# A change to a kernel

A Trainium2 kernel in Tile for eight cores. Each change is traced through the code before it is run; then its result is given, and at the end why.

## The inputs

From the reference program:

~~~python
kernel_name = 'mk_prb_d2_jaxref_r4_730af6'
~~~

The reference program's inputs, by name, type and shape, before any split over the cores:

~~~text
L0_attn_x: bfloat16 [1, 4096, 256]
L0_attn_W_q: bfloat16 [256, 256]
L0_attn_W_k: bfloat16 [256, 256]
L0_attn_W_v: bfloat16 [256, 256]
L0_attn_W_g: bfloat16 [256, 256]
L0_attn_W_o: bfloat16 [256, 256]
L0_attn_log_decay: bfloat16 [256]
L0_ffn_expert_sel: bfloat16 [16, 256]
L0_ffn_keys: bfloat16 [16, 256, 128]
L0_ffn_values: bfloat16 [16, 128, 256]
L1_attn_Wg: bfloat16 [4, 256, 256]
L1_attn_bg: bfloat16 [4, 256]
L1_attn_Wv: bfloat16 [4, 256, 256]
L1_attn_bv: bfloat16 [4, 256]
L1_attn_Wd: bfloat16 [4, 256, 256]
L1_attn_bd: bfloat16 [4, 256]
L1_attn_gate_W: bfloat16 [256, 4]
L1_ffn_gate_w: bfloat16 [8, 256]
L1_ffn_gate_b: bfloat16 [8]
L1_ffn_expert_bias: bfloat16 [8]
L1_ffn_w1: bfloat16 [8, 256, 1024]
L1_ffn_b1: bfloat16 [8, 1024]
L1_ffn_w2: bfloat16 [8, 1024, 256]
L1_ffn_b2: bfloat16 [8, 256]
~~~

## The kernel

This version passes the check below.

~~~python
from contextlib import ExitStack
import concourse.bass as bass
import concourse.tile as tile
from concourse import mybir
from concourse.libnrt import PhysicalAddress
from concourse.replica_groups import get_dma_mask_from_physical, logical_to_physical_core_id
BF = mybir.dt.bfloat16
F32 = mybir.dt.float32
F16 = mybir.dt.float16
I32 = mybir.dt.int32
A = mybir.AluOpType
ACT = mybir.ActivationFunctionType
AX = mybir.AxisListType
NT = 4
NB = 15
NS = NB * 64
PAIRS = [(0, 1), (2, 3), (4, 8), (5, 9), (6, 10), (7, 11), (12, 13), (14,)]
PAIR_LO = [(0, 3, 128, 0), (3, 3, 64, 320), (6, 2, 128, 768)]
PAIR_HI = [(0, 2, 128, 0), (2, 4, 64, 448), (6, 2, 128, 768)]
GROUPS = [list(range(8))]
def input_shard_spec():
    return {"L0_attn_x": (None, ("core_a", "core_b", "hbm"), None)}
def kernel(tc, ins, outs):
    nc = tc.nc
    ins = {k: v[:] for k, v in ins.items()}
    out = outs[0]
    x_in = ins["L0_attn_x"]
    pid = nc.vector.partition_id()
    with ExitStack() as st:
        cp = st.enter_context(tc.sbuf_pool(name="const", bufs=1))
        wp = st.enter_context(tc.sbuf_pool(name="work", bufs=1))
        sp = st.enter_context(tc.sbuf_pool(name="stream", bufs=3))
        zp = st.enter_context(tc.sbuf_pool(name="zs", bufs=4))
        dp = st.enter_context(tc.tile_pool(name="dram", bufs=1, space=bass.MemoryType.DRAM))
        pm = st.enter_context(tc.psum_pool(name="pm", bufs=4))
        pa = st.enter_context(tc.psum_pool(name="pa", bufs=1))
        ps = st.enter_context(tc.psum_pool(name="ps", bufs=2))
        def sb(shape, dt, name, pool=wp, tag=None):
            return pool.tile(shape, dt, name=name, tag=tag or name)
        def mm(o, l, r, start, stop):
            return nc.tensor.matmul(o, l, r, start=start, stop=stop, skip_group_check=True)
        def after(later, earlier):
            tc.add_manual_dep(later.ins, earlier.ins.name, mybir.DependencyInfo(mybir.DependencyClass.NoSync, mybir.DependencyReason.DATA), reason="queue order")
        x = sb([128, NT, 256], BF, "x")
        xr = x_in[0].rearrange("(j p) d -> p j d", p=128)
        nc.sync.dma_start(out=x[:, 0:2], in_=xr[:, 0:2])
        nc.scalar.dma_start(out=x[:, 2:4], in_=xr[:, 2:4])
        W5 = sb([128, 5, 2, 256], BF, "W5", cp)
        w5 = {}
        for i, n in enumerate(("q", "k", "g", "v", "o")):
            src = ins["L0_attn_W_" + n]
            w5[n] = W5[:, i]
            nc.sync.dma_start(out=w5[n], in_=src.rearrange("(o p) d -> p o d", p=128) if n == "o" else src.rearrange("(p o) d -> p o d", o=2))
        sm24 = sb([24, 256], BF, "sm24", cp)
        nc.scalar.dma_start(out=sm24[0:16, :], in_=ins["L0_ffn_expert_sel"])
        nc.scalar.dma_start(out=sm24[16:24, :], in_=ins["L1_ffn_gate_w"])
        ld = sb([128, 1], BF, "ld", cp)
        nc.scalar.dma_start(out=ld[:], in_=ins["L0_attn_log_decay"][0:1].partition_broadcast(128))
        keys = sb([128, 16, 2, 128], BF, "keys", tag="T4a")
        for q in range(2):
            nc.sync.dma_start(out=keys[:, q * 8:(q + 1) * 8], in_=ins["L0_ffn_keys"][q * 8:(q + 1) * 8].rearrange("e (p k) h -> p e k h", k=2))
        vals = sb([128, 16, 256], BF, "vals", tag="T4b")
        nc.sync.dma_start(out=vals[:], in_=ins["L0_ffn_values"].rearrange("e h v -> h e v"))
        ones = sb([128, 128], BF, "ones", cp)
        nc.vector.memset(ones[:], 1.0)
        mhalf = sb([128, NT], F32, "mhalf", cp)
        nc.vector.memset(mhalf[:], -0.5)
        warm = sb([128, 1], F32, "warm", cp)
        nc.scalar.activation(out=warm[:], in_=mhalf[:, 0:1], func=ACT.Sigmoid)
        pw = ps.tile([128, 4, 128], F32, name="pt")
        for i in range(8):
            mm(pw[:], ones[:], ones[:].unsqueeze(1).broadcast_to([128, 4, 128]), start=True, stop=True)
        ident = sb([128, 128], BF, "ident", cp)
        nc.gpsimd.affine_select(out=ident[:], in_=ones[:], pattern=[[1, 128]], compare_op=A.is_equal, fill=0.0, base=0, channel_multiplier=-1)
        class LN:
            def __init__(self, src, name):
                self.src = src
                self.xn = sb([128, NT, 256], BF, name + "xn")
                self.xT = sb([128, 2, 512], BF, name + "xT")
                self.mv = sb([128, NT, 2], F32, name + "mv")
                self.rs = sb([128, NT], F32, name + "rs")
            def stats(self, js):
                for j in js:
                    st6 = sp.tile([128, 6], F32, name="st6")
                    nc.vector.bn_stats(out=st6[:], in_=self.src[:, j])
                    nc.vector.bn_aggr(out=self.mv[:, j], in_=st6[:])
                s = slice(js[0], js[-1] + 1)
                nc.vector.tensor_scalar(out=self.rs[:, s], in0=self.mv[:, s, 1], scalar1=1e-5, scalar2=None, op0=A.add)
                nc.gpsimd.tensor_tensor(out=self.rs[:, s], in0=self.rs[:, s], in1=mhalf[:, s], op=A.pow)
            def norm(self, js, copy):
                for j in js:
                    nc.vector.tensor_scalar(out=self.xn[:, j], in0=self.src[:, j], scalar1=self.mv[:, j, 0:1], scalar2=self.rs[:, j:j + 1], op0=A.subtract, op1=A.mult)
                n = len(js)
                ptt = ps.tile([128, 2, n, 128], BF, name="pt")
                for i, j in enumerate(js):
                    for k in range(2):
                        nc.tensor.transpose(ptt[:, k, i], self.xn[:, j, k::2], ident[:])
                return copy(out=self.xT[:, :, js[0] * 128:(js[-1] + 1) * 128], in_=ptt[:].rearrange("p k j t -> p k (j t)"))
        smT = sb([128, 2, 24], BF, "smT", cp)
        pt = ps.tile([128, 2, 24], BF, name="pt")
        for k in range(2):
            nc.tensor.transpose(pt[:, k], sm24[:, k::2], ident[0:24, 0:24])
        nc.scalar.copy(out=smT[:], in_=pt[:])
        Msb = sb([128, 2, 256], BF, "Msb", cp)
        pM = pm.tile([128, 2, 256], F32, name="mm")
        for d1 in range(2):
            for o in range(2):
                mm(pM[:, d1], w5["q"][:, o, d1::2], w5["k"][:, o], start=(d1 == 0 and o == 0), stop=(d1 == 1 and o == 1))
        nc.scalar.copy(out=Msb[:], in_=pM[:])
        ln1 = LN(x, "a")
        for js in ((0, 1), (2, 3)):
            ln1.stats(js)
        ln1.norm((0, 1), nc.scalar.copy)
        last_x = ln1.norm((2, 3), nc.vector.tensor_copy)
        xT = ln1.xT
        wT = {}
        for n in ("v", "g", "o"):
            t = sb([128, 2, 256], BF, "wT_" + n, cp)
            pt = ps.tile([128, 2, 256], BF, name="pt")
            for o in range(2):
                for k in range(2):
                    nc.tensor.transpose(pt[:, k, o * 128:(o + 1) * 128], w5[n][:, o, k::2], ident[:])
            (nc.scalar.copy if n == "g" else nc.vector.tensor_copy)(out=t[:], in_=pt[:])
            wT[n] = t
        m01 = sb([128, 128], BF, "m01", cp)
        nc.gpsimd.affine_select(out=m01[:], in_=ones[:], pattern=[[1, 128]], compare_op=A.is_ge, fill=0.0, base=0, channel_multiplier=-1)
        nc.gpsimd.affine_select(out=m01[:], in_=m01[:], pattern=[[-32, 4], [0, 32]], compare_op=A.is_ge, fill=0.0, base=0, channel_multiplier=1)
        dec = sb([128, 1], F32, "dec", cp)
        nc.scalar.activation(out=dec[:], in_=ld[:], func=ACT.Sigmoid)
        dmask = sb([128, 128], F32, "dmask", cp)
        dstep = sb([128, 128], F32, "dstep", cp)
        ds_ = nc.vector.tensor_scalar(out=dstep[:], in0=m01[:], scalar1=dec[:], scalar2=None, op0=A.mult)
        after(ds_, last_x)
        nc.vector.tensor_tensor_scan(out=dmask[:], data0=dstep[:], data1=ident[:], initial=0.0, op0=A.mult, op1=A.add)
        U = sb([128, 128], BF, "U", cp)
        nc.gpsimd.affine_select(out=U[:], in_=ones[:], pattern=[[1, 128]], compare_op=A.is_ge, fill=0.0, base=-1, channel_multiplier=-1)
        def iota(shape, dt, name, pattern, base, cm):
            t = sb(shape, dt, name, cp)
            nc.gpsimd.iota(t[:], pattern=pattern, base=base, channel_multiplier=cm, allow_small_or_imprecise_dtypes=True)
            return t
        iot = iota([128, NS], F16, "iot", [[1, NS]], 0, 0)
        k64 = iota([128, 7], F32, "k64", [[64, 7]], 64, 0)
        e64 = iota([128, 8], F32, "e64", [[64, 8]], 0, 0)
        sidx = sb([128, 8], F32, "sidx", cp)
        sid2 = sb([128, 8], F32, "sid2", cp)
        for t, runs in ((sidx, PAIR_LO), (sid2, PAIR_HI)):
            for lo, n, step, base in runs:
                nc.gpsimd.iota(t[:, lo:lo + n], pattern=[[step, n]], base=base, channel_multiplier=1, allow_small_or_imprecise_dtypes=True)
        nc.gpsimd.tensor_copy(out=sidx[64:128], in_=sid2[64:128])
        bidx = iota([128, 8], F32, "bidx", [[1, 8]], 0, 0)
        rsel = sb([128, 8, 9], BF, "rsel", cp)
        nc.gpsimd.affine_select(out=rsel[:], in_=ones[:, 0:72].rearrange("p (r i) -> p r i", i=9), pattern=[[1, 8], [-1, 9]], compare_op=A.is_equal, fill=0.0, base=0, channel_multiplier=0)
        rev = iota([128, 8], F32, "rev", [[-1, 8]], 8, 0)
        id16 = sb([128, 128], F16, "id16", cp)
        nc.gpsimd.tensor_copy(out=id16[:], in_=ident[:])
        f8 = sb([64, 8], F32, "f8", cp)
        f8_ = nc.vector.tensor_reduce(out=f8[:], in_=ident[0:64, 0:64].rearrange("p (e f) -> p f e", e=8), axis=AX.X, op=A.add)
        e8 = sb([64, 8], F32, "e8", cp)
        e8_ = nc.vector.tensor_reduce(out=e8[:], in_=ident[0:64, 0:64].rearrange("p (e f) -> p e f", e=8), axis=AX.X, op=A.add)
        nc.vector.tensor_tensor(out=e8[:], in0=e8[:], in1=bidx[0:64], op=A.mult)
        after(f8_, ds_)
        after(e8_, f8_)
        mysel = sb([128, 9], BF, "mysel", cp)
        my_ = nc.vector.tensor_copy(out=mysel[:], in_=rsel[:].rearrange("p r i -> p (r i)")[:, bass.ds(pid * 9, 9)])
        after(my_, e8_)
        pdv = sb([64, 1], F32, "pdv", cp)
        nc.vector.tensor_reduce(out=pdv[:], in_=e8[:], axis=AX.X, op=A.add)
        b24 = sb([24, 128], BF, "b24", cp)
        for i, n in enumerate(("bg", "bv", "bd")):
            nc.gpsimd.dma_start(out=b24[i * 8:(i + 1) * 8, :], in_=ins["L1_attn_" + n].rearrange("m (h p) -> (m h) p", p=128))
        b1n = sb([64, 128], BF, "b1n", cp)
        nc.gpsimd.dma_start(out=b1n[:], in_=ins["L1_ffn_b1"].rearrange("e (f p) -> (e f) p", p=128))
        b2 = sb([8, 256], BF, "b2", cp)
        nc.gpsimd.dma_start(out=b2[:], in_=ins["L1_ffn_b2"])
        gW = sb([128, 2, 4], BF, "gW", cp)
        nc.gpsimd.dma_start(out=gW[:], in_=ins["L1_attn_gate_W"].rearrange("(p k) m -> p k m", k=2))
        gb = sb([1, 2, 8], BF, "gb", cp)
        nc.gpsimd.dma_start(out=gb[:, 0], in_=ins["L1_ffn_gate_b"].unsqueeze(0))
        nc.gpsimd.dma_start(out=gb[:, 1], in_=ins["L1_ffn_expert_bias"].unsqueeze(0))
        bT = sb([128, 88], F32, "bT", cp)
        r1 = sb([128, NT, 256], F32, "r1")
        for j in range(NT):
            nc.gpsimd.tensor_scalar(out=r1[:, j], in0=x[:, j], scalar1=ln1.mv[:, j, 0:1], scalar2=ln1.rs[:, j:j + 1], op0=A.subtract, op1=A.mult)
            nc.gpsimd.tensor_tensor(out=r1[:, j], in0=r1[:, j], in1=x[:, j], op=A.add)
        selT = sb([16, 512], BF, "selT")
        p = pm.tile([128, 512], F32, name="mm")
        for k in range(2):
            mm(p[0:16, :], smT[:, k, 0:16], xT[:, k], start=(k == 0), stop=(k == 1))
        nc.scalar.activation(out=selT[:], in_=p[0:16, :], func=ACT.Sigmoid)
        wa = {}
        for n in ("Wg", "Wv", "Wd"):
            wa[n] = sb([128, 4, 2, 256], BF, "a" + n, cp)
        def load_wa(m2, names=("Wg", "Wv", "Wd")):
            return [nc.sync.dma_start(out=wa[n][:, m2 * 2:m2 * 2 + 2], in_=ins["L1_attn_" + n][m2 * 2:m2 * 2 + 2].rearrange("m (p k) e -> p m k e", k=2)) for n in names]
        selb = [sb([128, 8, 512], BF, f"selb{i}", tag=("T10", "S0")[i]) for i in range(2)]
        sel_d = dp.tile([16, 512], BF, name="sel_d")
        load_wa(0, ("Wg",))
        nc.sync.dma_start(out=sel_d[:], in_=selT[:])
        for q in range(4):
            last_sel = nc.sync.dma_start(out=selb[q // 2][:, q % 2 * 4:q % 2 * 4 + 4], in_=sel_d[q * 4:(q + 1) * 4, :].flatten().partition_broadcast(128))
        def after_sel(d):
            after(d, last_sel)
        for d in load_wa(0, ("Wv", "Wd")) + load_wa(1):
            after_sel(d)
        w1 = sb([128, 8, 2, 1024], BF, "w1", cp)
        w2 = sb([128, 8, 8, 256], BF, "w2", cp)
        for e in range(0, 8, 2):
            after_sel(nc.sync.dma_start(out=w1[:, e:e + 2], in_=ins["L1_ffn_w1"][e:e + 2].rearrange("e (p k) f -> p e k f", k=2)))
            after_sel(nc.sync.dma_start(out=w2[:, e:e + 2], in_=ins["L1_ffn_w2"][e:e + 2].rearrange("e (f p) d -> p e f d", p=128)))
        YT = sb([128, 2, 512], BF, "YT")
        gate = sb([128, 2, 512], BF, "gate")
        for o in range(2):
            p = pm.tile([128, 512], F32, name="mm")
            for k in range(2):
                mm(p[:], Msb[:, k, o::2], xT[:, k], start=(k == 0), stop=(k == 1))
            (nc.vector.tensor_copy if o else nc.scalar.copy)(out=YT[:, o], in_=p[:])
        V = sb([128, NT, 256], BF, "V")
        for j2 in range(2):
            p = pm.tile([128, 2, 256], F32, name="mm")
            for j in range(2):
                for k in range(2):
                    jj = j2 * 2 + j
                    mm(p[:, j], xT[:, k, jj * 128:(jj + 1) * 128], wT["v"][:, k], start=(j == 0 and k == 0), stop=(j == 1 and k == 1))
            nc.vector.tensor_copy(out=V[:, j2 * 2:j2 * 2 + 2], in_=p[:])
        for o in range(2):
            p = pm.tile([128, 512], F32, name="mm")
            for k in range(2):
                mm(p[:], wT["g"][:, k, o * 128:(o + 1) * 128], xT[:, k], start=(k == 0), stop=(k == 1))
            nc.scalar.activation(out=gate[:, o], in_=p[:], func=ACT.Sigmoid)
        ST = sb([128, NT, 128], BF, "ST")
        p = pm.tile([128, NT, 128], F32, name="mm")
        for j in range(NT):
            for k in range(2):
                mm(p[:, j], xT[:, k, j * 128:(j + 1) * 128], YT[:, k, j * 128:(j + 1) * 128], start=(j == 0 and k == 0), stop=(j == NT - 1 and k == 1))
        nc.vector.tensor_tensor(out=ST[:], in0=p[:], in1=dmask[:].unsqueeze(1).broadcast_to([128, NT, 128]), op=A.mult)
        gO = sb([128, 2, 512], BF, "gO")
        for o in range(2):
            p = pm.tile([128, NT, 128], F32, name="mm")
            for j in range(NT):
                mm(p[:, j], V[:, j, o * 128:(o + 1) * 128], ST[:, j], start=(j == 0), stop=(j == NT - 1))
            nc.vector.tensor_tensor(out=gO[:, o], in0=p[:].rearrange("p j t -> p (j t)"), in1=gate[:, o], op=A.mult)
        acc = [pa.tile([128, 2, 256], F32, name=f"acc{i}") for i in range(2)]
        scT = sb([128, 16, 512], BF, "scT", tag="T2")
        x1 = sb([128, NT, 256], F32, "x1")
        ln2 = LN(x1, "b")
        xT2 = ln2.xT
        def scores(hf):
            ts = slice(hf * 256, hf * 256 + 256)
            for e2 in range(8):
                p = pm.tile([128, 2, 256], F32, name="mm")
                for i in range(2):
                    for k in range(2):
                        mm(p[:, i], keys[:, e2 * 2 + i, k], xT[:, k, ts], start=(i == 0 and k == 0), stop=(i == 1 and k == 1))
                o = scT[:, e2 * 2:e2 * 2 + 2, ts]
                sl = selb[e2 // 4][:, e2 % 4 * 2:e2 % 4 * 2 + 2, ts]
                if e2 % 2 or (hf == 0 and e2 < 4):
                    nc.scalar.activation(out=o, in_=p[:], func=ACT.Relu)
                    nc.vector.tensor_tensor(out=o, in0=o, in1=sl, op=A.mult)
                else:
                    nc.vector.scalar_tensor_tensor(out=o, in0=p[:], scalar=0.0, in1=sl, op0=A.max, op1=A.mult)
        def val(j):
            for o in range(2):
                mm(acc[j // 2][:, j % 2], gO[:, o, j * 128:(j + 1) * 128], wT["o"][:, o], start=(j % 2 == 0 and o == 0), stop=False)
            for e in range(16):
                last = mm(acc[j // 2][:, j % 2], scT[:, e, j * 128:(j + 1) * 128], vals[:, e], start=False, stop=(e == 15))
            return last
        def resid(j):
            nc.vector.tensor_tensor(out=x1[:, j], in0=acc[j // 2][:, j % 2], in1=r1[:, j], op=A.add)
        def ln2_of(j):
            resid(j)
            ln2.stats((j,))
            ln2.norm((j,), nc.scalar.copy)
        scores(0)
        for j in range(2):
            v_ = val(j)
            if j == 0:
                first_val = v_
            ln2_of(j)
        pt = ps.tile([128, 88], BF, name="pt")
        btr = nc.tensor.transpose(pt[:, 0:24], b24[:], ident[0:24, 0:24])
        after(btr, first_val)
        nc.tensor.transpose(pt[:, 24:88], b1n[:], ident[0:64, 0:64])
        nc.scalar.copy(out=bT[:], in_=pt[:])
        scores(1)
        for j in range(2, 4):
            val(j)
            ln2_of(j)
        xn2 = ln2.xn
        lg = sb([128, NT, 12], F32, "lg")
        p = pa.tile([128, NT, 12], F32, name="plg", tag="acc0")
        for j in range(NT):
            for k in range(2):
                mm(p[:, j, 0:8], xT2[:, k, j * 128:(j + 1) * 128], smT[:, k, 16:24], start=(j == 0 and k == 0), stop=False)
                mm(p[:, j, 8:12], xT2[:, k, j * 128:(j + 1) * 128], gW[:, k], start=False, stop=False)
            for i in range(2):
                mm(p[:, j, 0:8], ones[0:1, :], gb[:, i], start=False, stop=(j == NT - 1 and i == 1))
        nc.vector.tensor_copy(out=lg[:], in_=p[:])
        def top1(v, n, name):
            mx = sb([128, NT], F32, name + "mx")
            c = sb([128, NT, n], F32, name + "c")
            m2 = sb([128, NT], F32, name + "m2")
            hot = sb([128, NT, n], BF if n == 8 else F32, name + "h")
            def b(t):
                return t[:].unsqueeze(2).broadcast_to([128, NT, n])
            nc.vector.tensor_reduce(out=mx[:], in_=v, axis=AX.X, op=A.max)
            nc.vector.tensor_tensor(out=c[:], in0=v, in1=b(mx), op=A.is_equal)
            nc.vector.tensor_tensor(out=c[:], in0=c[:], in1=rev[:, 8 - n:8].unsqueeze(1).broadcast_to([128, NT, n]), op=A.mult)
            nc.vector.tensor_reduce(out=m2[:], in_=c[:], axis=AX.X, op=A.max)
            nc.vector.tensor_tensor(out=hot[:], in0=c[:], in1=b(m2), op=A.is_equal)
            return mx, hot
        _, oh = top1(lg[:, :, 0:8], 8, "oh")
        pr = pa.tile([128, NT + 1, 8], F32, name="prk", tag="acc1")
        seq = []
        for j in range(NT):
            seq += [(j, ones, i) for i in range(j)] + [(j, U, j)]
        seq += [(NT, ones, i) for i in range(NT)]
        for n, (j, l, i) in enumerate(seq):
            mm(pr[:, j], l[:], oh[:, i], start=(n == 0), stop=(n == len(seq) - 1))
        rk = sb([128, NT + 1, 8], F32, "rk")
        nc.vector.tensor_copy(out=rk[:], in_=pr[:])
        ge = sb([128, 8, 7], F32, "ge")
        nc.vector.tensor_tensor(out=ge[:], in0=rk[:, NT].unsqueeze(2).broadcast_to([128, 8, 7]), in1=k64[:].unsqueeze(1).broadcast_to([128, 8, 7]), op=A.is_gt)
        ob = sb([128, 8], F32, "ob")
        nc.vector.tensor_reduce(out=ob[:], in_=ge[:], axis=AX.X, op=A.add)
        oi = sb([128, 8], F32, "oi")
        nc.vector.tensor_tensor_scan(out=oi[:], data0=ob[:], data1=ob[:], initial=0.0, op0=A.add, op1=A.bypass)
        le = sb([64, 7, 8], F32, "le")
        nc.vector.tensor_tensor(out=le[:], in0=oi[0:64].unsqueeze(1).broadcast_to([64, 7, 8]), in1=bidx[0:64, 0:7].unsqueeze(2).broadcast_to([64, 7, 8]), op=A.is_le)
        ef = sb([64, 7], F32, "ef")
        nc.vector.tensor_reduce(out=ef[:], in_=le[:], axis=AX.X, op=A.add)
        eidx = sb([1, 7], I32, "eidx")
        nc.vector.tensor_scalar(out=eidx[:], in0=ef[0:1], scalar1=7.0, scalar2=None, op0=A.min)
        cst = sb([128, 8], F32, "cst")
        nc.vector.tensor_tensor(out=cst[:], in0=oi[:], in1=ob[:], op=A.subtract)
        nc.vector.tensor_scalar(out=cst[:], in0=cst[:], scalar1=64.0, scalar2=448.0, op0=A.mult, op1=A.add)
        nc.vector.tensor_tensor(out=cst[:], in0=cst[:], in1=e64[:], op=A.subtract)
        def b8(t):
            return t[:].unsqueeze(1).broadcast_to([128, NT, 8])
        po = sb([128, NT, 8], F32, "po")
        nc.vector.scalar_tensor_tensor(out=po[:], in0=rk[:, 0:NT], scalar=64.0, in1=b8(cst), op0=A.is_ge, op1=A.mult)
        nc.vector.tensor_tensor(out=po[:], in0=po[:], in1=rk[:, 0:NT], op=A.add)
        nc.vector.tensor_tensor(out=po[:], in0=po[:], in1=b8(e64), op=A.add)
        nc.vector.tensor_tensor(out=po[:], in0=po[:], in1=oh[:], op=A.mult)
        pos = sb([128, NT], F32, "pos")
        nc.vector.tensor_reduce(out=pos[:], in_=po[:], axis=AX.X, op=A.add)
        pos16 = sb([128, NT], F16, "pos16")
        nc.vector.tensor_copy(out=pos16[:], in_=pos[:])
        P = []
        for j in range(NT):
            t = sb([128, NS], BF, f"P{j}", tag=("YT", "gate", "V", "gO")[j])
            last_P = nc.vector.tensor_scalar(out=t[:], in0=iot[:], scalar1=pos[:, j:j + 1], scalar2=None, op0=A.is_equal)
            P.append(t)
        W = [None] * NB
        ovb = sb([128, 7, 8], F32, "ovb")
        for e in range(8):
            W[e] = (w1[:, e], w2[:, e], bT[:, 24 + e * 8:32 + e * 8], e * 64)
        stags = ["T4a", "T4b", "S0"]
        def load_overflow(b):
            rv = nc.sync.value_load(eidx[0:1, b:b + 1], min_val=0, max_val=7)
            if b < 3:
                sg = sb([128, 4096], BF, f"sg{b}", tag=stags[b])
                a1 = sg[:, 0:2048].rearrange("p (k f) -> p k f", k=2)
                a2 = sg[:, 2048:4096].rearrange("p (f d) -> p f d", f=8)
            else:
                a1, a2 = w1[:, b - 3], w2[:, b - 3]
            nc.sync.dma_start(out=a1, in_=ins["L1_ffn_w1"][bass.ds(rv, 1)].rearrange("o (p k) f -> p (o k) f", k=2))
            nc.sync.dma_start(out=a2, in_=ins["L1_ffn_w2"][bass.ds(rv, 1)].rearrange("o (f p) d -> p (o f) d", p=128))
            W[8 + b] = (a1, a2, ovb[:, b], 512 + b * 64)
        for b in range(3):
            load_overflow(b)
        g4 = lg[:, :, 8:12]
        t1, h1 = top1(g4, 4, "g1")
        g4b = sb([128, NT, 4], F32, "g4b")
        nc.vector.scalar_tensor_tensor(out=g4b[:], in0=h1[:], scalar=-3e38, in1=g4, op0=A.mult, op1=A.add)
        t2, h2 = top1(g4b[:], 4, "g2")
        dlt = sb([128, NT], F32, "dlt")
        wA = sb([128, NT], F32, "wA")
        wB = sb([128, NT], F32, "wB")
        nc.vector.tensor_tensor(out=dlt[:], in0=t1[:], in1=t2[:], op=A.subtract)
        nc.scalar.activation(out=wA[:], in_=dlt[:], func=ACT.Sigmoid)
        nc.scalar.activation(out=wB[:], in_=dlt[:], func=ACT.Sigmoid, scale=-1.0)
        comb = sb([128, NT, 4], BF, "comb")
        nc.vector.tensor_tensor(out=h1[:], in0=h1[:], in1=wA[:].unsqueeze(2).broadcast_to([128, NT, 4]), op=A.mult)
        nc.vector.tensor_tensor(out=h2[:], in0=h2[:], in1=wB[:].unsqueeze(2).broadcast_to([128, NT, 4]), op=A.mult)
        nc.vector.tensor_tensor(out=comb[:], in0=h1[:], in1=h2[:], op=A.add)
        hA = sb([128, 2, 8, 512], BF, "hA", tag="T2")
        hs, Ac = hA[:, 0], hA[:, 1]
        snd = sb([128, 2, 8], F32, "snd")
        rcv = sb([128, 8, 16], F32, "rcv")
        SRC = (("Wg", ACT.Sigmoid), ("Wv", ACT.Tanh), ("Wd", ACT.Sigmoid))
        Z = [None] * 8
        last_scan = None
        def proj(c, lo, hi):
            m, h = c // 2, c % 2
            if Z[c] is None:
                Z[c] = [zp.tile([128, 512], F32 if n == "Wd" else BF, name="z" + n) for n, _ in SRC] + [zp.tile([128, 512], BF, name="xs")]
            n_ = hi - lo
            if n_ == 512:
                pz = [pm.tile([128, 512], F32, name="mm")[:] for _ in SRC]
            else:
                pgv = pm.tile([128, 2, 256], F32, name="mm")
                pd = pm.tile([128, 256], F32, name="mm")
                pz = [pgv[:, 0], pgv[:, 1], pd[:]]
            for i, (n, f) in enumerate(SRC):
                packed = n_ < 512 and i < 2
                for k in range(2):
                    mm(pz[i], wa[n][:, m, k, h * 128:(h + 1) * 128], xT2[:, k, lo:hi], start=(k == 0 and not (packed and i == 1)), stop=(k == 1 and not (packed and i == 0)))
            for i, (n, f) in enumerate(SRC):
                nc.scalar.activation(out=Z[c][i][:, lo:hi], in_=pz[i], func=f, bias=bT[:, i * 8 + c:i * 8 + c + 1])
            zg, zv, a, xs = (t[:, lo:hi] for t in Z[c])
            nc.vector.tensor_tensor(out=xs, in0=zg, in1=zv, op=A.mult)
            nc.scalar.activation(out=a, in_=a, func=ACT.Copy, scale=0.998, bias=0.001)
        def scan(c):
            nonlocal last_scan
            a, xs = Z[c][2], Z[c][3]
            for i in (nc.vector.tensor_tensor_scan(out=hs[:, c], data0=a[:], data1=xs[:], initial=0.0, op0=A.mult, op1=A.add), nc.vector.tensor_tensor_scan(out=Ac[:, c], data0=a[:], data1=a[:], initial=1.0, op0=A.mult, op1=A.bypass)):
                last_scan = i
                if c < 4:
                    after(i, last_P)
            nc.scalar.copy(out=snd[:, :, c], in_=hA[:, :, c, 511])
            for i in range(2):
                nc.gpsimd.tensor_tensor(out=hA[:, i, c], in0=hA[:, i, c], in1=combb[:, c // 2], op=A.mult)
        for c in range(3):
            proj(c, 0, 256)
        for c in range(3):
            proj(c, 256, 512)
        proj(3, 0, 512)
        ev = [sb([128, 8, 256], BF, f"ev{j}", cp, tag=("aWg", "aWv", "aWd", "W5")[j]) for j in range(NT)]
        car = sb([128, 3, 8, 9], F32, "car")
        nc.vector.memset(car[:, 0:2], 0.0)
        cin = sb([128, 8], F32, "cin")
        dg = sb([128, 8, 128], BF, "dg", tag="axn")
        def carries():
            cc = st.enter_context(tc.collective(replica_groups=GROUPS, shared_outs=[rcv[:]] + [t[:] for t in ev], sems=1 + NT))
            cc.remote_dma_broadcast_einops(rcv[:], snd[:].rearrange("p i c -> p (i c)"), remote_sem=cc.sems[0], repeat="R p f -> S p R f")
            cc.wait_inc(cc.sems[0], 16, acquire=[rcv[:]])
            for i in range(2):
                nc.vector.tensor_copy(out=car[:, 1 - i, :, 1:9], in_=rcv[:, :, i * 8:i * 8 + 8].rearrange("p r c -> p c r"))
            cf = [car[:, i].rearrange("p c r -> p (c r)") for i in range(3)]
            nc.vector.tensor_tensor_scan(out=cf[2], data0=cf[0], data1=cf[1], initial=0.0, op0=A.mult, op1=A.add)
            nc.vector.tensor_tensor(out=car[:, 2], in0=car[:, 2], in1=mysel[:].unsqueeze(1).broadcast_to([128, 8, 9]), op=A.mult)
            nc.vector.tensor_reduce(out=cin[:], in_=car[:, 2], axis=AX.X, op=A.add)
            for c in range(8):
                if c % 3 < 2:
                    nc.vector.tensor_scalar(out=dg[:, c], in0=ident[:], scalar1=cin[:, c:c + 1], scalar2=None, op0=A.mult)
                else:
                    nc.scalar.activation(out=dg[:, c], in_=ident[:], func=ACT.Copy, scale=cin[:, c:c + 1])
            return cc
        xg = [sb([128, NS], BF, f"xg{k}", tag=("x", "axT")[k]) for k in range(2)]
        for lo, hi in ((0, 512), (512, NS)):
            for k in range(2):
                p = pm.tile([128, 512], F32, name="mm")
                for j in range(NT):
                    mm(p[:, 0:hi - lo], xn2[:, j, k::2], P[j][:, lo:hi], start=(j == 0), stop=(j == NT - 1))
                nc.scalar.copy(out=xg[k][:, lo:hi], in_=p[:, 0:hi - lo])
        y = sb([128, 8, 256], BF, "y")
        nc.gpsimd.memset(y[64:128, 7], 0.0)
        def up(b):
            a1, a2, bias, lo = W[b]
            ph = pm.tile([128, 8, 64], F32, name="mm")
            for f in range(8):
                for k in range(2):
                    mm(ph[:, f], a1[:, k, f * 128:(f + 1) * 128], xg[k][:, lo:lo + 64], start=(f == 0 and k == 0), stop=(f == 7 and k == 1))
            hb = sp.tile([128, 8, 64], BF, name="hb")
            nc.vector.tensor_tensor(out=hb[:], in0=ph[:], in1=bias.unsqueeze(2).broadcast_to([128, 8, 64]), op=A.add)
            hT = sp.tile([128, 8, 64], BF, name="hT")
            nc.scalar.activation(out=hT[:], in_=hb[:], func=ACT.Relu)
            return hT
        def down(s_, hts):
            py = ps.tile([128, 256], F32, name="pt")
            for f in range(8):
                for i, hT in enumerate(hts):
                    mm(py[i * 64:(i + 1) * 64], hT[:, f], W[PAIRS[s_][i]][1][:, f], start=(f == 0), stop=(f == 7))
            n = 64 * len(hts)
            nc.scalar.copy(out=y[0:n, s_], in_=py[0:n])
        prev = None
        eh = sb([64, 7], F32, "eh")
        nc.vector.tensor_scalar(out=eh[:], in0=ef[:], scalar1=pdv[:], scalar2=None, op0=A.is_equal)
        bsel = sb([64, 7, 8], BF, "bsel")
        nc.vector.tensor_tensor(out=bsel[:], in0=eh[:].unsqueeze(2).broadcast_to([64, 7, 8]), in1=f8[:].unsqueeze(1).broadcast_to([64, 7, 8]), op=A.mult)
        pbs = pa.tile([128, 7, 8], F32, name="pbs", tag="acc0")
        mm(pbs[:], b1n[:], bsel[:], start=True, stop=True)
        nc.scalar.copy(out=ovb[:], in_=pbs[:])
        ohT = sb([8, 512], BF, "ohT", tag="selT")
        pt = ps.tile([8, 512], BF, name="pt")
        for j in range(NT):
            nc.tensor.transpose(pt[:, j * 128:(j + 1) * 128], oh[:, j], ident[:])
        nc.scalar.copy(out=ohT[:], in_=pt[:])
        pb = pa.tile([128, NT, 128], F32, name="ppos", tag="acc1")
        for j in range(NT):
            mm(pb[:, j], pos16[:, j:j + 1].broadcast_to([128, 128]), id16[:], start=(j == 0), stop=(j == NT - 1))
        posb = sb([128, 512], F16, "posb", tag="ST")
        nc.scalar.copy(out=posb[:], in_=pb[:].rearrange("p j t -> p (j t)"))
        combb = sb([128, 4, 512], BF, "combb", tag="r1")
        for m in range(4):
            p = pa.tile([128, NT, 128], F32, name=f"pcb{m}", tag=f"acc{m % 2}")
            for j in range(NT):
                mm(p[:, j], comb[:, j, m:m + 1].broadcast_to([128, 128]), ident[:], start=(j == 0), stop=(j == NT - 1))
            nc.scalar.copy(out=combb[:, m], in_=p[:].rearrange("p j t -> p (j t)"))
        scan(0)
        for s_ in range(8):
            hts = [up(b) for b in PAIRS[s_]]
            if prev is not None:
                down(s_ - 1, prev)
                if s_ < 3:
                    load_overflow(1 + 2 * s_)
                    load_overflow(2 + 2 * s_)
            prev = hts
            for c in range(1 + 2 * s_, min(8, 3 + 2 * s_)):
                if c >= 4:
                    proj(c, 0, 512)
                scan(c)
            if s_ == 3:
                cc = carries()
        down(7, prev)
        PT = sb([128, 8, 512], BF, "PT", tag="T10")
        for s_ in range(8):
            pt_ = nc.vector.tensor_scalar(out=PT[:, s_], in0=posb[:], scalar1=sidx[:, s_:s_ + 1], scalar2=None, op0=A.is_equal)
            after(pt_, last_scan)
        acc2 = [pa.tile([128, 2, 256], F32, name=f"acc{i}") for i in range(2)]
        for j in range(NT):
            ts = slice(j * 128, (j + 1) * 128)
            o = acc2[j % 2][:, j // 2]
            mm(o, ohT[:, ts], b2[:], start=(j < 2), stop=False)
            for c in range(8):
                h = c % 2
                mm(o[:, h * 128:(h + 1) * 128], hs[:, c, ts], ident[:], start=False, stop=False)
            for s_ in range(8):
                mm(o, PT[:, s_, ts], y[:, s_], start=False, stop=False)
            for c in range(8):
                h = c % 2
                mm(o[:, h * 128:(h + 1) * 128], Ac[:, c, ts], dg[:, c], start=False, stop=(c == 7 and j >= 2))
            nc.vector.tensor_tensor(out=ev[j][:, 0], in0=o, in1=x1[:, j], op=A.add)
        outr = out[0].rearrange("(r j p) d -> j p r d", r=8, p=128)
        for arm in tc.SwitchCoreId([mybir.EngineType.Pool, mybir.EngineType.SP]):
            r = arm.logical % 8
            first = arm.logical - r
            phys = [logical_to_physical_core_id(first + q, arm.node_id_4) for q in range(8)]
            masks = [get_dma_mask_from_physical(ph, phys[0]) for ph in phys]
            if r:
                pa_ = PhysicalAddress.from_phys(phys[0], node_id=arm.node_id_4)
                for j in range(NT):
                    cc.remote_dma(ev[j][:, r], ev[j][:, 0], remote_sem=cc.sems[1 + j], pid=pa_.pnc, routing_id=pa_.rid, dma_engine_mask=masks[r])
            else:
                for j in range(NT):
                    cc.wait_inc(cc.sems[1 + j], sum(m.bit_count() for m in masks[1:]), acquire=[ev[j][:]])
                for j in range(NT):
                    nc.sync.dma_start(out=outr[j], in_=ev[j][:])
~~~

## The check

Each version is built for the chip and then run in the instruction-level simulator with its race detector on. The run must end, and the outputs must be finite and agree with the reference within bounds. A version can fail by a data race, a semaphore race, a deadlock, NaN or inf, wrong values, a read of memory that it has not written, or a refusal by the build. The simulator fills memory that was never written with NaN and refuses most reads of bytes that still belong to an earlier tile. Tile gives a tile its slot at its first write; tiles of one tag take their slots in the order in which the code first writes them, while other ready work may be reordered; a deadlock over slots is found when the kernel is built.

## Change 1, to the kernel above

~~~diff
--- before.py
+++ after.py
@@ -14,9 +14,17 @@
 NT = 4
 NB = 15
 NS = NB * 64
-PAIRS = [(0, 1), (2, 3), (4, 8), (5, 9), (6, 10), (7, 11), (12, 13), (14,)]
-PAIR_LO = [(0, 3, 128, 0), (3, 3, 64, 320), (6, 2, 128, 768)]
-PAIR_HI = [(0, 2, 128, 0), (2, 4, 64, 448), (6, 2, 128, 768)]
+PAIRS = [range(b, min(b + 2, NB)) for b in range(0, NB, 2)]
+class Pinned:
+    on = False
+    def __init__(self, tc, engine):
+        self.tc, self.engine = tc, engine
+    def __getattr__(self, name):
+        call = getattr(self.engine, name)
+        def pinned(*args, **kw):
+            ins = call(*args, **kw)
+            return self.tc.keep_in_program_order(ins) if Pinned.on else ins
+        return pinned
 GROUPS = [list(range(8))]
 def input_shard_spec():
     return {"L0_attn_x": (None, ("core_a", "core_b", "hbm"), None)}
@@ -24,6 +32,8 @@
     nc = tc.nc
     ins = {k: v[:] for k, v in ins.items()}
     out = outs[0]
+    Pinned.on = False
+    PE, DVE, AC = (Pinned(tc, e) for e in (nc.tensor, nc.vector, nc.scalar))
     x_in = ins["L0_attn_x"]
     pid = nc.vector.partition_id()
     with ExitStack() as st:
@@ -38,7 +48,7 @@
         def sb(shape, dt, name, pool=wp, tag=None):
             return pool.tile(shape, dt, name=name, tag=tag or name)
         def mm(o, l, r, start, stop):
-            return nc.tensor.matmul(o, l, r, start=start, stop=stop, skip_group_check=True)
+            return PE.matmul(o, l, r, start=start, stop=stop, skip_group_check=True)
         def after(later, earlier):
             tc.add_manual_dep(later.ins, earlier.ins.name, mybir.DependencyInfo(mybir.DependencyClass.NoSync, mybir.DependencyReason.DATA), reason="queue order")
         x = sb([128, NT, 256], BF, "x")
@@ -141,12 +151,7 @@
         iot = iota([128, NS], F16, "iot", [[1, NS]], 0, 0)
         k64 = iota([128, 7], F32, "k64", [[64, 7]], 64, 0)
         e64 = iota([128, 8], F32, "e64", [[64, 8]], 0, 0)
-        sidx = sb([128, 8], F32, "sidx", cp)
-        sid2 = sb([128, 8], F32, "sid2", cp)
-        for t, runs in ((sidx, PAIR_LO), (sid2, PAIR_HI)):
-            for lo, n, step, base in runs:
-                nc.gpsimd.iota(t[:, lo:lo + n], pattern=[[step, n]], base=base, channel_multiplier=1, allow_small_or_imprecise_dtypes=True)
-        nc.gpsimd.tensor_copy(out=sidx[64:128], in_=sid2[64:128])
+        sidx = iota([128, 8], F32, "sidx", [[128, 8]], 0, 1)
         bidx = iota([128, 8], F32, "bidx", [[1, 8]], 0, 0)
         rsel = sb([128, 8, 9], BF, "rsel", cp)
         nc.gpsimd.affine_select(out=rsel[:], in_=ones[:, 0:72].rearrange("p (r i) -> p r i", i=9), pattern=[[1, 8], [-1, 9]], compare_op=A.is_equal, fill=0.0, base=0, channel_multiplier=0)
@@ -389,7 +394,6 @@
         rcv = sb([128, 8, 16], F32, "rcv")
         SRC = (("Wg", ACT.Sigmoid), ("Wv", ACT.Tanh), ("Wd", ACT.Sigmoid))
         Z = [None] * 8
-        last_scan = None
         def proj(c, lo, hi):
             m, h = c // 2, c % 2
             if Z[c] is None:
@@ -406,18 +410,15 @@
                 for k in range(2):
                     mm(pz[i], wa[n][:, m, k, h * 128:(h + 1) * 128], xT2[:, k, lo:hi], start=(k == 0 and not (packed and i == 1)), stop=(k == 1 and not (packed and i == 0)))
             for i, (n, f) in enumerate(SRC):
-                nc.scalar.activation(out=Z[c][i][:, lo:hi], in_=pz[i], func=f, bias=bT[:, i * 8 + c:i * 8 + c + 1])
+                AC.activation(out=Z[c][i][:, lo:hi], in_=pz[i], func=f, bias=bT[:, i * 8 + c:i * 8 + c + 1])
             zg, zv, a, xs = (t[:, lo:hi] for t in Z[c])
-            nc.vector.tensor_tensor(out=xs, in0=zg, in1=zv, op=A.mult)
-            nc.scalar.activation(out=a, in_=a, func=ACT.Copy, scale=0.998, bias=0.001)
+            DVE.tensor_tensor(out=xs, in0=zg, in1=zv, op=A.mult)
+            AC.activation(out=a, in_=a, func=ACT.Copy, scale=0.998, bias=0.001)
         def scan(c):
-            nonlocal last_scan
             a, xs = Z[c][2], Z[c][3]
-            for i in (nc.vector.tensor_tensor_scan(out=hs[:, c], data0=a[:], data1=xs[:], initial=0.0, op0=A.mult, op1=A.add), nc.vector.tensor_tensor_scan(out=Ac[:, c], data0=a[:], data1=a[:], initial=1.0, op0=A.mult, op1=A.bypass)):
-                last_scan = i
-                if c < 4:
-                    after(i, last_P)
-            nc.scalar.copy(out=snd[:, :, c], in_=hA[:, :, c, 511])
+            DVE.tensor_tensor_scan(out=hs[:, c], data0=a[:], data1=xs[:], initial=0.0, op0=A.mult, op1=A.add)
+            DVE.tensor_tensor_scan(out=Ac[:, c], data0=a[:], data1=a[:], initial=1.0, op0=A.mult, op1=A.bypass)
+            nc.gpsimd.tensor_copy(out=snd[:, :, c], in_=hA[:, :, c, 511])
             for i in range(2):
                 nc.gpsimd.tensor_tensor(out=hA[:, i, c], in0=hA[:, i, c], in1=combb[:, c // 2], op=A.mult)
         for c in range(3):
@@ -427,32 +428,33 @@
         proj(3, 0, 512)
         ev = [sb([128, 8, 256], BF, f"ev{j}", cp, tag=("aWg", "aWv", "aWd", "W5")[j]) for j in range(NT)]
         car = sb([128, 3, 8, 9], F32, "car")
-        nc.vector.memset(car[:, 0:2], 0.0)
+        DVE.memset(car[:, 0:2], 0.0)
         cin = sb([128, 8], F32, "cin")
         dg = sb([128, 8, 128], BF, "dg", tag="axn")
         def carries():
             cc = st.enter_context(tc.collective(replica_groups=GROUPS, shared_outs=[rcv[:]] + [t[:] for t in ev], sems=1 + NT))
             cc.remote_dma_broadcast_einops(rcv[:], snd[:].rearrange("p i c -> p (i c)"), remote_sem=cc.sems[0], repeat="R p f -> S p R f")
             cc.wait_inc(cc.sems[0], 16, acquire=[rcv[:]])
+            return cc
+        def carry_in():
             for i in range(2):
-                nc.vector.tensor_copy(out=car[:, 1 - i, :, 1:9], in_=rcv[:, :, i * 8:i * 8 + 8].rearrange("p r c -> p c r"))
+                DVE.tensor_copy(out=car[:, 1 - i, :, 1:9], in_=rcv[:, :, i * 8:i * 8 + 8].rearrange("p r c -> p c r"))
             cf = [car[:, i].rearrange("p c r -> p (c r)") for i in range(3)]
-            nc.vector.tensor_tensor_scan(out=cf[2], data0=cf[0], data1=cf[1], initial=0.0, op0=A.mult, op1=A.add)
-            nc.vector.tensor_tensor(out=car[:, 2], in0=car[:, 2], in1=mysel[:].unsqueeze(1).broadcast_to([128, 8, 9]), op=A.mult)
-            nc.vector.tensor_reduce(out=cin[:], in_=car[:, 2], axis=AX.X, op=A.add)
+            DVE.tensor_tensor_scan(out=cf[2], data0=cf[0], data1=cf[1], initial=0.0, op0=A.mult, op1=A.add)
+            DVE.tensor_tensor(out=car[:, 2], in0=car[:, 2], in1=mysel[:].unsqueeze(1).broadcast_to([128, 8, 9]), op=A.mult)
+            DVE.tensor_reduce(out=cin[:], in_=car[:, 2], axis=AX.X, op=A.add)
             for c in range(8):
                 if c % 3 < 2:
-                    nc.vector.tensor_scalar(out=dg[:, c], in0=ident[:], scalar1=cin[:, c:c + 1], scalar2=None, op0=A.mult)
+                    DVE.tensor_scalar(out=dg[:, c], in0=ident[:], scalar1=cin[:, c:c + 1], scalar2=None, op0=A.mult)
                 else:
-                    nc.scalar.activation(out=dg[:, c], in_=ident[:], func=ACT.Copy, scale=cin[:, c:c + 1])
-            return cc
+                    AC.activation(out=dg[:, c], in_=ident[:], func=ACT.Copy, scale=cin[:, c:c + 1])
         xg = [sb([128, NS], BF, f"xg{k}", tag=("x", "axT")[k]) for k in range(2)]
-        for lo, hi in ((0, 512), (512, NS)):
+        def gather(lo, hi):
             for k in range(2):
                 p = pm.tile([128, 512], F32, name="mm")
                 for j in range(NT):
                     mm(p[:, 0:hi - lo], xn2[:, j, k::2], P[j][:, lo:hi], start=(j == 0), stop=(j == NT - 1))
-                nc.scalar.copy(out=xg[k][:, lo:hi], in_=p[:, 0:hi - lo])
+                AC.copy(out=xg[k][:, lo:hi], in_=p[:, 0:hi - lo])
         y = sb([128, 8, 256], BF, "y")
         nc.gpsimd.memset(y[64:128, 7], 0.0)
         def up(b):
@@ -462,9 +464,9 @@
                 for k in range(2):
                     mm(ph[:, f], a1[:, k, f * 128:(f + 1) * 128], xg[k][:, lo:lo + 64], start=(f == 0 and k == 0), stop=(f == 7 and k == 1))
             hb = sp.tile([128, 8, 64], BF, name="hb")
-            nc.vector.tensor_tensor(out=hb[:], in0=ph[:], in1=bias.unsqueeze(2).broadcast_to([128, 8, 64]), op=A.add)
+            DVE.tensor_tensor(out=hb[:], in0=ph[:], in1=bias.unsqueeze(2).broadcast_to([128, 8, 64]), op=A.add)
             hT = sp.tile([128, 8, 64], BF, name="hT")
-            nc.scalar.activation(out=hT[:], in_=hb[:], func=ACT.Relu)
+            AC.activation(out=hT[:], in_=hb[:], func=ACT.Relu)
             return hT
         def down(s_, hts):
             py = ps.tile([128, 256], F32, name="pt")
@@ -472,65 +474,109 @@
                 for i, hT in enumerate(hts):
                     mm(py[i * 64:(i + 1) * 64], hT[:, f], W[PAIRS[s_][i]][1][:, f], start=(f == 0), stop=(f == 7))
             n = 64 * len(hts)
-            nc.scalar.copy(out=y[0:n, s_], in_=py[0:n])
-        prev = None
+            AC.copy(out=y[0:n, s_], in_=py[0:n])
         eh = sb([64, 7], F32, "eh")
-        nc.vector.tensor_scalar(out=eh[:], in0=ef[:], scalar1=pdv[:], scalar2=None, op0=A.is_equal)
+        DVE.tensor_scalar(out=eh[:], in0=ef[:], scalar1=pdv[:], scalar2=None, op0=A.is_equal)
         bsel = sb([64, 7, 8], BF, "bsel")
-        nc.vector.tensor_tensor(out=bsel[:], in0=eh[:].unsqueeze(2).broadcast_to([64, 7, 8]), in1=f8[:].unsqueeze(1).broadcast_to([64, 7, 8]), op=A.mult)
+        DVE.tensor_tensor(out=bsel[:], in0=eh[:].unsqueeze(2).broadcast_to([64, 7, 8]), in1=f8[:].unsqueeze(1).broadcast_to([64, 7, 8]), op=A.mult)
         pbs = pa.tile([128, 7, 8], F32, name="pbs", tag="acc0")
         mm(pbs[:], b1n[:], bsel[:], start=True, stop=True)
-        nc.scalar.copy(out=ovb[:], in_=pbs[:])
+        AC.copy(out=ovb[:], in_=pbs[:])
         ohT = sb([8, 512], BF, "ohT", tag="selT")
         pt = ps.tile([8, 512], BF, name="pt")
         for j in range(NT):
-            nc.tensor.transpose(pt[:, j * 128:(j + 1) * 128], oh[:, j], ident[:])
-        nc.scalar.copy(out=ohT[:], in_=pt[:])
+            PE.transpose(pt[:, j * 128:(j + 1) * 128], oh[:, j], ident[:])
+        AC.copy(out=ohT[:], in_=pt[:])
         pb = pa.tile([128, NT, 128], F32, name="ppos", tag="acc1")
         for j in range(NT):
             mm(pb[:, j], pos16[:, j:j + 1].broadcast_to([128, 128]), id16[:], start=(j == 0), stop=(j == NT - 1))
         posb = sb([128, 512], F16, "posb", tag="ST")
-        nc.scalar.copy(out=posb[:], in_=pb[:].rearrange("p j t -> p (j t)"))
+        AC.copy(out=posb[:], in_=pb[:].rearrange("p j t -> p (j t)"))
         combb = sb([128, 4, 512], BF, "combb", tag="r1")
-        for m in range(4):
+        PT = sb([128, 8, 512], BF, "PT", tag="T10")
+        def comb_rows(m):
             p = pa.tile([128, NT, 128], F32, name=f"pcb{m}", tag=f"acc{m % 2}")
             for j in range(NT):
                 mm(p[:, j], comb[:, j, m:m + 1].broadcast_to([128, 128]), ident[:], start=(j == 0), stop=(j == NT - 1))
-            nc.scalar.copy(out=combb[:, m], in_=p[:].rearrange("p j t -> p (j t)"))
+            AC.copy(out=combb[:, m], in_=p[:].rearrange("p j t -> p (j t)"))
+        def place(s_):
+            DVE.tensor_scalar(out=PT[:, s_], in0=posb[:], scalar1=sidx[:, s_:s_ + 1], scalar2=None, op0=A.is_equal)
+        def tok(j):
+            return slice(j * 128, (j + 1) * 128), acc2[j % 2][:, j // 2]
+        def add_b2(j):
+            ts, o = tok(j)
+            mm(o, ohT[:, ts], b2[:], start=(j < 2), stop=False)
+        def add_hs(j, c):
+            ts, o = tok(j)
+            mm(o[:, c % 2 * 128:(c % 2 + 1) * 128], hs[:, c, ts], ident[:], start=False, stop=False)
+        def scatter(j, s_):
+            ts, o = tok(j)
+            mm(o, PT[:, s_, ts], y[:, s_], start=False, stop=False)
+        Pinned.on = True
+        gather(0, 512)
+        gather(512, NS)
         scan(0)
+        comb_rows(0)
+        comb_rows(1)
+        H = {}
+        for b in (0, 1):
+            H[b] = up(b)
+        scan(1)
+        comb_rows(2)
+        comb_rows(3)
+        for s_ in range(4):
+            proj(4 + s_, 0, 512)
+            down(s_, [H[b] for b in PAIRS[s_]])
+            if s_ < 2:
+                load_overflow(3 + 2 * s_)
+                load_overflow(4 + 2 * s_)
+            scan(2 + s_)
+            for b in PAIRS[s_ + 1]:
+                H[b] = up(b)
+        acc2 = [pa.tile([128, 2, 256], F32, name=f"acc{i}") for i in range(2)]
+        for j in range(NT):
+            add_b2(j)
+        scan(6)
+        for j in range(NT):
+            for c in range(3):
+                add_hs(j, c)
+        down(4, [H[b] for b in PAIRS[4]])
+        for b in PAIRS[5]:
+            H[b] = up(b)
+        scan(7)
+        cc = carries()
+        for j in range(NT):
+            for c in range(3, 5):
+                add_hs(j, c)
+        down(5, [H[b] for b in PAIRS[5]])
+        for b in PAIRS[6]:
+            H[b] = up(b)
         for s_ in range(8):
-            hts = [up(b) for b in PAIRS[s_]]
-            if prev is not None:
-                down(s_ - 1, prev)
-                if s_ < 3:
-                    load_overflow(1 + 2 * s_)
-                    load_overflow(2 + 2 * s_)
-            prev = hts
-            for c in range(1 + 2 * s_, min(8, 3 + 2 * s_)):
-                if c >= 4:
-                    proj(c, 0, 512)
-                scan(c)
-            if s_ == 3:
-                cc = carries()
-        down(7, prev)
-        PT = sb([128, 8, 512], BF, "PT", tag="T10")
-        for s_ in range(8):
-            pt_ = nc.vector.tensor_scalar(out=PT[:, s_], in0=posb[:], scalar1=sidx[:, s_:s_ + 1], scalar2=None, op0=A.is_equal)
-            after(pt_, last_scan)
-        acc2 = [pa.tile([128, 2, 256], F32, name=f"acc{i}") for i in range(2)]
-        for j in range(NT):
-            ts = slice(j * 128, (j + 1) * 128)
-            o = acc2[j % 2][:, j // 2]
-            mm(o, ohT[:, ts], b2[:], start=(j < 2), stop=False)
-            for c in range(8):
-                h = c % 2
-                mm(o[:, h * 128:(h + 1) * 128], hs[:, c, ts], ident[:], start=False, stop=False)
-            for s_ in range(8):
-                mm(o, PT[:, s_, ts], y[:, s_], start=False, stop=False)
+            place(s_)
+        for j in range(NT):
+            for c in range(5, 7):
+                add_hs(j, c)
+        for j in range(NT):
+            for s_ in range(3):
+                scatter(j, s_)
+        down(6, [H[b] for b in PAIRS[6]])
+        H[14] = up(14)
+        for j in range(NT):
+            add_hs(j, 7)
+        for j in range(NT):
+            for s_ in range(3, 6):
+                scatter(j, s_)
+        carry_in()
+        down(7, [H[14]])
+        for j in range(NT):
+            scatter(j, 6)
+        for j in range(NT):
+            ts, o = tok(j)
+            scatter(j, 7)
             for c in range(8):
                 h = c % 2
                 mm(o[:, h * 128:(h + 1) * 128], Ac[:, c, ts], dg[:, c], start=False, stop=(c == 7 and j >= 2))
-            nc.vector.tensor_tensor(out=ev[j][:, 0], in0=o, in1=x1[:, j], op=A.add)
+            DVE.tensor_tensor(out=ev[j][:, 0], in0=o, in1=x1[:, j], op=A.add)
         outr = out[0].rearrange("(r j p) d -> j p r d", r=8, p=128)
         for arm in tc.SwitchCoreId([mybir.EngineType.Pool, mybir.EngineType.SP]):
             r = arm.logical % 8
~~~

### Trace

1. Hunks in order.
   - `PAIRS` becomes consecutive pairs, and `Pinned` is added with a class flag `on`.
   - `PE`, `DVE`, `AC` wrap the three engines, and `mm` goes through `PE`.
   - `sidx` is one iota `[[128, 8]]`; `sid2` and its copy go.
   - `last_scan` and the `after` edges go; `proj` and `scan` use the wrappers; the `snd` copy moves from ACT to GpSimd.
   - `carries` splits into `carries` and `carry_in`; the gather loop becomes `gather(lo, hi)`.
   - `up` and `down` are wrapped. `comb_rows`, `place`, `add_b2`, `add_hs`, `scatter` become functions over `combb` (tag r1), `PT` (tag T10), `acc2` (tags acc0, acc1).
   - The last loop is written out as a fixed sequence of calls.

2. Do the new pairs agree with `sidx`? `range(b, min(b + 2, NB))` over b = 0, 2, ..., 14 gives (0,1), (2,3), ..., (12,13), (14). Block e holds positions from `e * 64`, and overflow block 8+b from `512 + b * 64` = (8+b)*64. Pair s therefore covers 128s to 128s+127. The iota gives 128s + p: for s = 0 p, for s = 3 384+p, for s = 7 896+p. Block 14 fills y[0:64, 7], and `nc.gpsimd.memset(y[64:128, 7], 0.0)` still covers the rest. The numbers agree.

3. Are overflow weights overwritten too early? `load_overflow(3 + 2 * s_)` at s_=0 loads b = 3, 4 into w1[:, 0] and w1[:, 1]; blocks 0 and 1 have had `up`, and `down(0)` precedes the load. At s_=1, b = 5, 6 take w1[:, 2] and w1[:, 3], after `down(1)`. Keys W[11] to W[14] exist before `up(11)` and later calls. Block 8 is first used by `up(8)` at s_=3, loaded by the earlier `for b in range(3)`. This closes.

4. Does program order on PE, DVE and ACT cycle through slots? The zs tags have 4 slots. `proj(4)` needs Z[0] free: `scan(0)` precedes it. `proj(5)` follows `scan(1)`, `proj(6)` follows `scan(2)`, and `proj(7)` follows `scan(3)` from s_=1. The `hT` tag has 3 slots: `down(0)` reads H[0], H[1] before `up(2)`, `up(3)`, so at most two live. `proj` at full width takes 3 of 4 `mm` banks, released by its own three activations. Tag acc0 passes pbs, pcb0, pcb2, acc2[0], each copied out before the next; acc1 likewise. Each release stands earlier in code than the write that needs it, so these tags show no cycle.

5. Is the moved `snd` copy legal? `nc.gpsimd.tensor_copy(out=snd[:, :, c], in_=hA[:, :, c, 511])` reads and writes SBUF only; the Trainium skill bars GpSimd only from PSUM. It precedes the in-place products on `hA`, and each partition stays on its own Q7 core. No fault here.

6. Now `combb`. Every `scan(c)` holds `nc.gpsimd.tensor_tensor(out=hA[:, i, c], in0=hA[:, i, c], in1=combb[:, c // 2], op=A.mult)`. Before the change the loop `for m in range(4)` with `nc.scalar.copy(out=combb[:, m], ...)` stood above `scan(0)`. Now that loop is only a definition, `def comb_rows(m)`, and nothing runs at the definition. Who writes combb[:, 0] before its first read?

7. The calls run by hand: `Pinned.on = True`, `gather(0, 512)`, `gather(512, NS)`, `scan(0)`, `comb_rows(0)`, `comb_rows(1)`. In `scan(0)`, c // 2 = 0, so both products (i = 0 and i = 1) read combb[:, 0], all 512 columns. The sole writer of that slice is `AC.copy(out=combb[:, m], ...)` with m = 0, in the call after. No other line writes `combb`. The read therefore has no earlier write to depend on.

8. Could reordering save it? Dependencies are traced in code order. The later copy against the earlier read is a write after a read, so it must come after the product, not before. GpSimd cannot be held for it. `combb` shares tag r1 with `r1`, 4096 bytes per partition each. Its slot comes only at its first write, so at the read the tile owns no written bytes: they are r1's old float32 residuals or nothing valid. This holds on every schedule.

9. Do other scans share it? `scan(1)` reads combb[:, 0] after `comb_rows(0)`. `scan(2)` reads combb[:, 1], written by `comb_rows(1)`. `scan(4)` and `scan(6)` read rows 2 and 3, written before the loop over s_. Only `scan(0)` is early.

10. Remaining places. `tok` reads `acc2`, assigned before the first `add_b2`. For bank acc0, `add_b2(0)` starts and `add_b2(2)` has start false in the other half: the Trainium skill's page on PSUM says that the first starting matmul clears the whole bank's bits, so the second overwrites fresh columns. Starts precede every `add_hs`. `place` reads `posb`, copied earlier, and PT takes T10 after selb[0]'s last reader in `scores`. `carry_in` follows `carries`, and `dg` is filled before the `Ac` products. `keep_in_program_order` is not printed, so nothing rests on it.

11. Weighing: one fault stands, the read of combb[:, 0] in `scan(0)` ahead of its only writer, certain on every schedule. The likely report is a read of unwritten or foreign bytes. A build that stumbles over a tile read before it has a slot is the lesser possibility, as a refusal or a slot deadlock. The forecast is failure by an unwritten read.

Verdict before the run: it reads memory that it has not written, or goes out of bounds (chance of passing: 4 in 100).

### Result

The version read memory that it had not written, or went out of bounds.

~~~text
concourse.bass_interp.WorkerFailure: Worker process crashed during simulation: 1 (exit code 1), 2 (exit code 1), 3 (exit code 1), 4 (exit code 1), 5 (exit code 1), 6 (exit code 1), 7 (exit code 1), 8 (exit code 1)
Worker 1 raised RuntimeError: Attempt to read data for sbuf tensor combb_901 (id: 146) accessed memory that's potentially conflicting with
- r1_274 (line 49, id: 52)
(The other workers' errors are in this exception's `raised`, and on stderr.)
~~~

## Trying a fix

Step 7 found this fault: in `scan(0)` the product on `hA` reads `combb[:, 0]` before `comb_rows(0)` writes it. The message's `combb_901` (id 146) meets `r1_274` (id 52), the earlier tile of tag `r1`. The row must be written first; `scan(0)` is the only early scan.

~~~diff
--- before.py
+++ after.py
@@ -516,6 +516,6 @@
         gather(0, 512)
         gather(512, NS)
+        comb_rows(0)
         scan(0)
-        comb_rows(0)
         comb_rows(1)
         H = {}
~~~

With `comb_rows(0)` first, the products of `scan(0)` depend on a written row, and `combb` owns its slot after the last `resid` read of `r1`. The order of tags acc0 and acc1 is unchanged, and no space is added. `comb_rows(0)` needs nothing from `scan(0)`, so the pinned queues gain no cycle. Rows 1 to 3 already precede their scans. The remaining risk is a second fault in the pinned tail that the crash hid. Chance of passing: 88 in 100.

The patched version passed the check.

The run confirms that `comb_rows(0)` ahead of `scan(0)` removes the refused read and that the crash hid no second fault that the check finds; the patched version was not run on a chip. The patch cures the fault: the products of `scan(0)` now wait for the row that they need. `scan` issues nothing on the PE or ACT wrappers, so the moved call keeps its place among their calls. No part of the change is given up, and no other place needs mending.

## Why change 1 failed

Dependencies follow code order: a read takes its data from writes that stand earlier in the code, and a later write can only wait for it. Before the change the whole `for m in range(4)` loop stood above `scan(0)`, so every row of `combb` had its writer first.

A chip would be harmed (not run): by the code order the product would multiply `hs` and `Ac` by leftover bytes, and both feed the output.

The trace in hindsight. Steps 7 and 8 decided it, and both hold: one ran the calls in order, the other tied the bytes to the tile that owned them before. Recounted: 4 × 256 × 4 and 4 × 512 × 2 are both 4096 bytes. The result settles the doubt in step 11, since the program built and the simulator refused the read. The patched version keeps the pairs, the overflow loads and the tag order of steps 2 to 4, so those raised no report there. The fault does not rest on `keep_in_program_order`, which step 10 marks as not printed.

To carry over. When a loop that fills a tile is turned into a function and its calls are interleaved by hand, check for each consumer, inside helpers too, that the call writing its slice comes earlier in code order, above all for a tile that reuses another tile's tag.
